# A change to a kernel

A Trainium2 kernel in raw Bass. Each change is traced through the code before it is run; then its result is given, and at the end why.

## The inputs

The reference program's inputs, by name, type and shape:

~~~text
x: float32 [1, 2048, 256]
ctx_1024: float32 [1, 1601, 256]
mask_BxSxS2_ik0: int32 [1, 2048, 1601]
g_xattn: float32 [2]
g_ffn: float32 [2]
L0_xattn_wq: float32 [256, 256]
L0_xattn_bq: float32 [256]
L0_xattn_wk: float32 [256, 256]
L0_xattn_bk: float32 [256]
L0_xattn_wv: float32 [256, 256]
L0_xattn_bv: float32 [256]
L0_xattn_wo: float32 [256, 256]
L0_xattn_bo: float32 [256]
L0_ffn_w1s: float32 [256, 1024]
L0_ffn_w2s: float32 [256, 1024]
L0_ffn_w3s: float32 [1024, 256]
L0_ffn_W1: float32 [8, 256, 1024]
L0_ffn_W2: float32 [8, 256, 1024]
L0_ffn_W3: float32 [8, 1024, 256]
L0_ffn_Wg: float32 [256, 8]
L1_xattn_wq: float32 [256, 256]
L1_xattn_bq: float32 [256]
L1_xattn_wk: float32 [256, 256]
L1_xattn_bk: float32 [256]
L1_xattn_wv: float32 [256, 256]
L1_xattn_bv: float32 [256]
L1_xattn_wo: float32 [256, 256]
L1_xattn_bo: float32 [256]
L1_ffn_W_gate_router: float32 [256, 8]
L1_ffn_expert_bias: float32 [8]
L1_ffn_Wg: float32 [8, 256, 192]
L1_ffn_Wu: float32 [8, 256, 192]
L1_ffn_Wd: float32 [8, 192, 256]
L1_ffn_Wg_s: float32 [256, 192]
L1_ffn_Wu_s: float32 [256, 192]
L1_ffn_Wd_s: float32 [192, 256]
~~~

## The kernel

This version passes the check below. Parts that the changes do not touch are left out, as marked.

~~~python
from contextlib import ExitStack
# ... lines 2 to 7 stand in the diff
ACT = mybir.ActivationFunctionType
AX = mybir.AxisListType
P = 128
T = 2048
D = 256
S = 1601
H = 16
DK = D // H
DB = D // P
QT = T // P
KT = -(-S // P)
# ... lines 19 to 28 stand in the diff
E = 8
RING = 3
# ... lines 31 to 36 stand in the diff
            eng.wait_ge(sem, value)
    else:
        eng.wait_ge(sem, value)
        if apart:
            eng.nop(nofuse=True)
class Scope:
    used = []
    def __init__(self, nc, ctx, stage):
        self.nc, self.ctx, self.stage = nc, ctx, stage
    def sb(self, name, shape, dt):
        return self.ctx.enter_context(self.nc.sbuf_tensor(f"{self.stage}_{name}", shape, dt))
    def ps(self, name, shape, dt):
        return self.ctx.enter_context(self.nc.psum_tensor(f"{self.stage}_{name}", shape, dt))
    def sem(self, name):
        made = self.ctx.enter_context(self.nc.semaphore(f"{self.stage}_{name}"))
        Scope.used.append(made.num)
        return made
def clear_semaphores(nc):
# ... lines 55 to 62 left out
    with nc.Block() as block:
        @block.gpsimd
# ... lines 65 to 75 stand in the diff
            pool.memset(const["ident"][:, :], 0.0).then_inc(filled, 1)
            pool.memset(const["ident_bf"][:, :], 0.0).then_inc(filled, 1)
            for n, m in enumerate((const["ident"], const["ident_bf"])):
                pool.wait_ge(filled, n + 1)
                pool.affine_select(out=m[:, :], in_=m[:, :], compare_op=ALU.not_equal, fill=1.0, base=0,
                                   pattern=[[-1, P]], channel_multiplier=1).then_inc(made, 1)
            pool.memset(const["ones"][:, :], 1.0).then_inc(filled, 1)
            pool.memset(const["zeros"][:, :], 0.0).then_inc(made, 1)
            pool.memset(const["earlier"][:, :], 1.0).then_inc(filled, 1)
            pool.wait_ge(filled, 4)
            pool.affine_select(out=const["earlier"][:, :], in_=const["earlier"][:, :], compare_op=ALU.is_gt, fill=0.0,
                               base=0, pattern=[[1, P]], channel_multiplier=-1).then_inc(made, 1)
            pool.wait_ge(made, 4)
            for n in range(const["number"].shape[1]):
                pool.memset(const["number"][:, n:n + 1], float(n)).then_inc(made, 1)
        @block.sync
        def _(sp):
# ... lines 93 to 98 stand in the diff
            act.activation(const["gates"][:, :], raw[:, :], ACT.Tanh).then_inc(gated, 1)
def prepare_context(nc, io, const, scratch, mask_q, unseen, x_now, stats):
    with ExitStack() as ctx:
        sc = Scope(nc, ctx, "ctx")
        order = "kvqo"
        names = [f"L{l}_xattn_w{w}" for w in order for l in range(2)]
        NW, WR, LOADS, VR = len(names), 4, 4, 2
# ... lines 106 to 108 left out
        c_t = sc.sb("c_t", [P, DB, S], F32)
        wk_t = sc.sb("wk_t", [P, 2, DB, D], F32)
# ... lines 111 to 118 stand in the diff
        ones = sc.sb("ones", [P, 1], BF16)
        bank = [sc.ps(f"bank{n}", [P, CH], F32) for n in range(4)]
        w_in = [sc.sem(f"w_in_{w}") for w in order]
        b_in, bv_in = sc.sem("b_in"), sc.sem("bv_in")
        c_in = [sc.sem(f"c_in{n}") for n in range(LOADS)]
        turned, copied = sc.sem("turned"), sc.sem("copied")
        b_turned, b_copied = sc.sem("b_turned"), sc.sem("b_copied")
        c_turned, c_copied = sc.sem("c_turned"), sc.sem("c_copied")
        k_ready, k_copied = sc.sem("k_ready"), sc.sem("k_copied")
        v_ready, v_added = sc.sem("v_ready"), sc.sem("v_added")
        v_stored = [sc.sem(f"v_stored{n}") for n in range(VR)]
        split = sc.sem("split")
        x_in, counted = sc.sem("x_in"), sc.sem("counted")
        k_stored = [sc.sem(f"k_stored{b}") for b in range(DB)]
# ... lines 133 to 137 left out
        chunks = [(l, b, c) for l, b in units for c in range(len(PIECES))]
        per = -(-(KT - 1) // LOADS)
        @block.gpsimd
        def _(pool):
# ... lines 142 to 144 left out
            for t in range(1, QT):
                pool.wait_ge(made, t + 1)
                pool.wait_ge(merged, t)
                pool.tensor_tensor(tile_sum[:, :], tile_sum[:, :], mask_q[:, t], ALU.add).then_inc(merged, 1)
        @block.sync
        def _(sp):
            def load_mask(t):
                if t >= 2:
                    sp.wait_ge(made, t - 1)
                sp.dma_start(raw[:, t % 2], io["mask_BxSxS2_ik0"][0, t * P:(t + 1) * P, :]).then_inc(landed[t % 2], 16)
            def load_weights(first, end):
                for n in range(first, end):
                    if n >= WR:
                        sp.wait_ge(turned, n - WR + 1)
# ... lines 159 to 162 left out
            load_mask(1)
            for n, (l, b) in enumerate(units):
# ... lines 165 to 171 stand in the diff
                    sp.dma_start(x_now[:, :, :], io["x"][0].rearrange("(t p) d -> p t d", p=P)).then_inc(x_in, 16)
            for kt in range(KT):
                kn = keys_of(kt)
                sp.wait_ge(v_added, kt + 1)
                sp.dma_start(scratch["v"][:, kt * P:kt * P + kn, :].rearrange("l p d -> p l d"), v_out[0:kn, kt % VR])\
# ... lines 177 to 181 left out
            for b in range(DB):
                sp.wait_ge(k_stored[b], 16 * 2 * PART)
        @block.tensor
        def _(pe):
            def turn_weight(n):
# ... lines 187 to 193 left out
                last.then_inc(turned, 1)
            for kt in range(KT):
                load = min(kt // per, LOADS - 1)
                pe.wait_ge(c_in[load], 16 if load < LOADS - 1 else 32)
                if kt >= 2:
                    pe.wait_ge(c_copied, kt - 1)
                kn = keys_of(kt)
# ... lines 201 to 207 left out
                turn_weight(n)
            pe.wait_ge(copied, 4)
# ... lines 210 to 216 stand in the diff
                                     start=(db == 0), stop=(db == DB - 1))
                last.then_inc(k_ready, 1)
            for kt in range(KT):
                if kt >= 2:
                    pe.wait_ge(v_added, kt - 1)
                kn = keys_of(kt)
                for db in range(DB):
# ... lines 224 to 230 stand in the diff
            pe.wait_ge(b_copied, 1)
            pe.wait_ge(merged, QT)
            for kt in range(KT):
                kn = keys_of(kt)
                pe.matmul(unseen[0:kn, kt:kt + 1], tile_sum[:, kt * P:kt * P + kn], ones[:, :], start=True, stop=True)
        @block.scalar
        def _(act):
# ... lines 238 to 241 left out
            act.dma_start(c_nat[0:keys_of(KT - 1), KT - 1], io["ctx_1024"][0, (KT - 1) * P:S, :])\
                .then_inc(c_in[LOADS - 1], 16)
            for n, name in enumerate(["L0_xattn_bq", "L0_xattn_bk", "L1_xattn_bq", "L1_xattn_bk"]):
                act.dma_start(b_nat[DB * n:DB * n + DB, :], io[name].rearrange("(b p) -> b p", p=P)).then_inc(b_in, 16)
            for l in range(2):
                for dst, name in ((bv[:, l], f"L{l}_xattn_bv"), (const["bo"][:, l], f"L{l}_xattn_bo")):
                    act.dma_start(dst, io[name].rearrange("(a n) -> a n", a=1).broadcast_to([P, D])).then_inc(bv_in, 16)
            def copy_weight(n):
                w, l = divmod(n, 2)
                dst = (wk_t[:, l], wv_t[:, :, l], const["wq_t"][:, l], const["wo_t"][:, l])[w]
                act.wait_ge(turned, n + 1)
                act.activation(dst, bank[n % 2][:, :].rearrange("p (b d) -> p b d", b=DB), ACT.Copy).then_inc(copied, 1)
            act.wait_ge(b_turned, 1)
            act.activation(const["bqk"][:, :], unseen[:, 0:4 * DB], ACT.Copy).then_inc(b_copied, 1)
            for n in range(4):
                copy_weight(n)
            act.wait_ge(b_copied, 1)
            for n, (l, b, c) in enumerate(chunks):
# ... lines 260 to 268 stand in the diff
        def _(dve):
            def convert(t):
                dve.wait_ge(landed[t % 2], 16 * (t // 2 + 1))
                dve.tensor_scalar(mask_q[:, t], raw[:, t % 2], 0.0, NEG, ALU.is_equal, ALU.mult).then_inc(made, 1)
            for kt in range(KT):
                kn = keys_of(kt)
                dve.wait_ge(c_turned, kt + 1)
                dve.tensor_copy(c_t[:, :, kt * P:kt * P + kn],
                                bank[2 + kt % 2][:, 0:DB * P].rearrange("p (b k) -> p b k", b=DB)[:, :, 0:kn])\
                    .then_inc(c_copied, 1)
# ... lines 279 to 288 stand in the diff
                dve.wait_ge(v_ready, kt + 1)
                if kt >= VR:
                    dve.wait_ge(v_stored[kt % VR], 16 * (kt // VR))
                dve.tensor_tensor(v_out[0:kn, kt % VR].rearrange("p l d -> p (l d)"), bank[2 + kt % 2][0:kn, :],
                                  bv[0:kn].rearrange("p l d -> p (l d)"), ALU.add).then_inc(v_added, 1)
                if AHEAD * len(units) + kt < QT:
                    convert(AHEAD * len(units) + kt)
# ... lines 296 to 311 stand in the diff
        self.KT = -(-size // P)
        self.late = late
        self.maxima_at = maxima_at
        self.copy_at = late + 1
        self.sums_at = min(late + 2, self.KT - 1)
        assert sum(n for _, n in pieces) == size and self.KT % RING == 1
    def keys_of(self, kt):
        return min(P, self.S - kt * P)
    def slice(self, k0, size):
        return slice(k0, k0 + size) if isinstance(self.first, int) else bass.ds(self.first + k0, size)
# ... lines 322 to 339 left out
def find_window(dve, turned, choice, window, ends_turned, stepped):
    first, last, start, fits, room = (choice[:, n:n + 1] for n in range(5))
    dve.wait_ge(ends_turned, 1)
    dve.tensor_reduce(first, turned[:, 0], AX.X, ALU.min).then_inc(stepped, 1)
    dve.tensor_reduce(last, turned[:, 1], AX.X, ALU.max).then_inc(stepped, 1)
    dve.wait_ge(stepped, 2)
    dve.tensor_scalar(start, first, float(S - WINDOW), None, ALU.min).then_inc(stepped, 1)
# ... lines 347 to 353 left out
def prepare_mask(nc, const, keys, mask_all, mask_q, mask_k):
    with ExitStack() as ctx:
        sc = Scope(nc, ctx, f"mask{keys.KT}")
        KT = keys.KT
        FIRST = min(8, KT)
        turn = [sc.ps(f"turn{n}", [P, 2 * FIRST * P], BF16) for n in range(2)]
        cut, turned, copied = sc.sem("cut"), sc.sem("turned"), sc.sem("copied")
# ... lines 361 to 377 stand in the diff
                    kn = keys.keys_of(kt)
                    last = pe.transpose(turn[t % 2][0:kn, kt * P:(kt + 1) * P], mask_q[:, t, kt * P:kt * P + kn],
                                        const["ident_bf"][:, :])
                last.then_inc(turned, 1)
        @block.scalar
        def _(act):
            for t in range(QT):
                act.wait_ge(turned, t + 1)
                src = turn[t % 2][:, :].rearrange("p (k q) -> p k q", q=P)
                for p, a, b in runs:
                    act.activation(mask_k[0:p, a:b, t * P:(t + 1) * P], src[0:p, a:b], ACT.Copy).then_inc(copied, 1)
def normalise(nc, const, stage, x_in, stats, x_nt, x_n):
    with ExitStack() as ctx:
        sc = Scope(nc, ctx, stage)
# ... lines 392 to 395 left out
        bank = [sc.ps(f"bank{n}", [P, CH], F32) for n in range(4)]
        spread, stable, rooted, inverted = (sc.sem(n) for n in ("spread", "stable", "rooted", "inverted"))
        scaled, turned = sc.sem("scaled"), sc.sem("turned")
# ... lines 399 to 425 left out
        def _(pe):
            for n in range(QT // 2):
                if n >= 4:
                    pe.wait_ge(copied[n % 2], (n - 4) // 2 + 1)
                for t in (2 * n, 2 * n + 1):
                    pe.wait_ge(scaled, t + 1)
                    for b in range(DB):
                        last = pe.transpose(bank[n % 4][:, ((t % 2) * DB + b) * P:((t % 2) * DB + b + 1) * P],
                                            x_n[:, t, b * P:(b + 1) * P], const["ident"][:, :])
                last.then_inc(turned, 1)
def project_queries(nc, const, scratch, l, x_nt, unseen=None, window=None):
# ... lines 437 to 444 stand in the diff
        bias_ready, numbered, scored, stepped = (sc.sem(n) for n in ("bias_ready", "numbered", "scored", "stepped"))
        if unseen is not None:
# ... lines 447 to 449 left out
            turned = unseen[0:1, 2 * P:4 * P].rearrange("a (n p) -> a n p", p=P)
# ... lines 451 to 453 left out
        halves = [(b, c) for b in range(DB) for c in range(0, NC, 2)]
        scale = float(DK) ** -0.5
        @block.gpsimd
        def _(pool):
            if unseen is not None:
                pool.iota(key_int[:, :], pattern=[[P, KT]], base=0, channel_multiplier=1).then_inc(numbered, 1)
                pool.wait_ge(numbered, 1)
                pool.tensor_copy(key[:, :], key_int[:, :]).then_inc(numbered, 1)
        @block.tensor
# ... lines 463 to 469 stand in the diff
                last.then_inc(ready, 1)
            if unseen is not None:
# ... lines 472 to 476 left out
        def _(act):
            act.activation(bias[:, :], const["bqk"][:, 2 * l * DB:(2 * l + 1) * DB], ACT.Copy, scale=scale)\
                .then_inc(bias_ready, 1)
# ... lines 480 to 505 stand in the diff
    tail_rows = S - (KT - 1) * P
# ... lines 507 to 521 stand in the diff
        p_bank = [sc.ps(f"p_bank{n}", [P, CH], F32) for n in range(RING)]
        o_bank = sc.ps("o_bank", [P, CH], F32)
        stack_in = [sc.sem(f"stack_in{n}") for n in range(RING)]
        values_in = sc.sem("values_in")
# ... lines 526 to 536 stand in the diff
        pv_done = sc.sem("pv_done")
# ... lines 538 to 546 stand in the diff
        assert ENTRIES % RING == 0
        def entries(mx, tail, fresh):
            steps, n = [], 0
            for s in range(KT):
                now = list(range(cuts[s], cuts[s + 1])) if mx else []
                if fresh and s == keys.maxima_at[0]:
                    now.insert(keys.maxima_at[1] if mx else 0, "maxima")
                now += ["sums"] * (s == keys.sums_at and tail)
                steps.append([(what, n + k) for k, what in enumerate(now)])
                n += len(now)
            return steps, n
        def entries_before(i):
# ... lines 559 to 564 stand in the diff
            return p_bank[ring_of(i, n)]
        def iterations(eng, body):
            def once(i):
                body(i, i % RING, i < H, i >= 2, 1 <= i <= H)
# ... lines 569 to 579 left out
        def pv_step(i, slot, s, tail, fresh):
            if s <= LATE:
                return (i - 2, (slot - 2) % RING, KT - LATE + s - 1) if tail else None
            return (i - 1, (slot - 1) % RING, s - 1 - LATE) if fresh else None
        @block.sync
# ... lines 585 to 594 stand in the diff
                    sp.wait_ge(tail_zero, 1)
                sp.dma_start(values[0:keys_of(kt), kt], scratch["v"][l, keys.slice(kt * P, keys_of(kt)), :])\
# ... lines 597 to 607 stand in the diff
                    load(i + 1, (slot + 1) % RING)
            def loop_body(i, slot, mx, tail, fresh):
                body(i, slot, mx, tail, fresh)
# ... lines 611 to 619 left out
            for i in range(H - RING, H + 1):
                body(i, i % RING, True, True, True)
            sp.wait_ge(cleared, 16 * len(clears))
        @block.gpsimd
        def _(pool):
# ... lines 625 to 632 stand in the diff
            def body(i, slot, mx, tail, fresh):
                if mx:
                    if not isinstance(i, int) or i >= RING:
                        wait(pool, pv_done, (i - 2) * KT, apart=True)
                    pool.tensor_copy(v_st[:, slot, :, 0:DK], values[:, :, bass.ds(i * DK, DK)]).then_inc(v_ready, 1)
# ... lines 638 to 644 stand in the diff
                if what == "maxima":
                    wait(pe, max_ready, i)
                    last = pe.transpose(bank[0:QT, 0:P], row_max[:, (slot - 1) % RING, :], const["ident"][:, :])
                elif what == "sums":
                    wait(pe, o_copied, i - 1)
                    for b in range(NC):
# ... lines 651 to 673 stand in the diff
                if kt == 0:
                    wait(pe, v_ready, h + 1)
                    if not isinstance(h, int) or h >= 1:
                        wait(pe, o_copied, h)
                wait(pe, exp_done, h * (2 * KT) + (2 * kt + 2))
# ... lines 679 to 683 left out
            def body(i, slot, mx, tail, fresh):
                if mx:
                    wait(pe, stack_in[slot], (i - slot) * (16 * LOADS // RING) + 16 * LOADS)
# ... lines 687 to 713 stand in the diff
                        wait(act, pv_done, (i - 1) * KT)
                        if not isinstance(i, int) or i >= 3:
                            wait(act, entry_ready, entries_before(i - 1) + sums_at)
                        act.activation(o_sb[:, :], o_bank[:, :], ACT.Copy).then_inc(o_copied, 1)
                    if now:
                        h, hs, kt = now
                        kn = keys_of(kt)
                        if not isinstance(h, int) or KT * h + kt >= RING:
# ... lines 722 to 734 stand in the diff
                if masked:
                    dve.tensor_tensor_reduce(junk[:, ring_of(i, n), 0:kn], bank_of(i, n)[:, 0:kn],
                                             mask_q[:, t, k0:k0 + kn], 1.0, -3.0e38, ALU.add, ALU.max, dst)\
                        .then_inc(entry_done, 1)
                else:
                    dve.tensor_reduce(dst, bank_of(i, n)[:, 0:kn], AX.X, ALU.max).then_inc(entry_done, 1)
# ... lines 741 to 755 stand in the diff
                dve.reciprocal(inv_sum[:, slot], sums[:, :, :, DK]).then_inc(inverted, 1)
                wait(dve, inverted, i - 1, apart=True)
                out = attn[:, :, bass.ds((i - 2) * DK, DK)].rearrange("p (c b) d -> p b c d", b=NC)
                dve.tensor_tensor(out, sums[:, :, :, 0:DK], inv_sum[:, slot].unsqueeze(3).to_broadcast([P, NC, NC, DK]),
                                  ALU.mult).then_inc(entry_done, 1)
            def body(i, slot, mx, tail, fresh):
                listed, many = entries(mx, tail, fresh)
# ... lines 763 to 770 left out
                if mx:
                    wait(dve, entry_done, entries_before(i) + many)
                    dve.tensor_reduce(row_max[:, slot, :], piece_max[:, slot], AX.X, ALU.max).then_inc(max_ready, 1)
# ... lines 774 to 777 left out
def attend_masked(nc, const, scratch, everything, attn, row_max, mask_all, window):
# ... lines 779 to 781 left out
    with nc.If(fits == 1):
        enter_branch(nc)
        with ExitStack() as masks:
            keys = Keys(start, WINDOW, [(0, WINDOW)], 2, (0, 2))
            sm = Scope(nc, masks, "window")
            mask_q, mask_k = sm.sb("mask_q", [P, QT, keys.S], BF16), sm.sb("mask_k", [P, keys.KT, T], BF16)
            prepare_mask(nc, const, keys, mask_all, mask_q, mask_k)
# ... lines 789 to 799 stand in the diff
        sc = Scope(nc, ctx, f"out{l}")
        x_in = x_now if x_src is None else sc.sb("x_in", [P, QT, D], F32)
        a_t = sc.sb("a_t", [P, DB, T], F32)
# ... lines 803 to 807 left out
        marked, turned = sc.sem("marked"), sc.sem("turned")
        copied = sc.sem("copied")
        ready, with_bias, added, counted = sc.sem("ready"), sc.sem("with_bias"), sc.sem("added"), sc.sem("counted")
# ... lines 811 to 884 left out
def route_and_share(nc, io, const, scratch, m, x_nt, x_n, acc, place, weight, slot_expert, resident=None):
    l, F, FW, FT, NS, K = m.l, m.F, m.FW, m.FT, m.NS, m.K
    with ExitStack() as ctx:
        sc = Scope(nc, ctx, f"share{l}")
# ... lines 889 to 891 left out
        bias = sc.sb("bias", [P, E], F32)
# ... lines 893 to 898 left out
        sums = sc.sb("sums", [P, 2, QT, E], F32)
# ... lines 900 to 1003 left out
        def _(dve):
            step = [0]
# ... lines 1006 to 1040 left out
            def place_tokens():
# ... lines 1042 to 1045 left out
                while d < QT:
                    dst = sums[:, now]
# ... lines 1048 to 1055 left out
                while d < E:
                    dst = ends[:, k]
# ... lines 1058 to 1085 left out
def run_slots(nc, io, const, scratch, m, slot_expert):
# ... lines 1087 to 1089 left out
    with ExitStack() as ctx:
        sc = Scope(nc, ctx, f"slots{l}")
        w_up = sc.sb("w_up", [P, 2, 2, DB, F], F32)
        w_dn = sc.sb("w_dn", [FW, 2, FT, D], F32)
        rows = sc.sb("rows", [P, 2, D], F32)
# ... lines 1095 to 1292 left out
def run_resident_slots(nc, const, scratch, m, slot_expert, resident):
    l, F, FW, FT, NS = m.l, m.F, m.FW, m.FT, m.NS
    HEAD, GROUP = 5, 3
    with ExitStack() as ctx:
        sc = Scope(nc, ctx, f"slots{l}")
        rows = sc.sb("rows", [P, NS, D], F32)
# ... lines 1299 to 1437 left out
def collect(nc, const, scratch, m, acc, place, weight, x_now, stats, x_dst):
    l, K = m.l, m.K
    with ExitStack() as ctx:
        sc = Scope(nc, ctx, f"collect{l}")
        back = sc.sb("back", [P, K, QT, D], F32)
        summed, final, stored, counted = sc.sem("summed"), sc.sem("final"), sc.sem("stored"), sc.sem("counted")
# ... lines 1444 to 1455 left out
        def _(sp):
            if x_dst is not None:
                for n in range(4):
                    sp.wait_ge(final, 4 * (n + 1))
                    sp.dma_start(x_dst.rearrange("(t p) d -> p t d", p=P)[:, 4 * n:4 * n + 4],
                                 x_now[:, 4 * n:4 * n + 4]).then_inc(stored, 16)
                sp.wait_ge(stored, 64)
        @block.vector
        def _(dve):
            for t in range(QT):
                dve.wait_ge(gathered[t], 16 * K)
                for k in range(K):
                    if l == 0:
                        dve.tensor_tensor(acc[:, t], acc[:, t], back[:, k, t], ALU.add).then_inc(summed, 1)
                    else:
                        dve.scalar_tensor_tensor(out=acc[:, t], in0=back[:, k, t], scalar=weight[:, k, t:t + 1],
                                                 in1=acc[:, t], op0=ALU.mult, op1=ALU.add).then_inc(summed, 1)
                    dve.wait_ge(summed, K * t + k + 1)
                dve.scalar_tensor_tensor(out=x_now[:, t], in0=acc[:, t], scalar=const["gates"][:, 2 + l:3 + l],
                                         in1=x_now[:, t], op0=ALU.mult, op1=ALU.add).then_inc(final, 1)
                if x_dst is None:
                    dve.wait_ge(final, t + 1)
                    dve.bn_stats(stats[:, t], x_now[:, t]).then_inc(counted, 1)
# ... lines 1479 to 1486 stand in the diff
    }
    with ExitStack() as ctx:
        sc = Scope(nc, ctx, "keep")
        const = {
            "ident": sc.sb("ident", [P, P], F32), "ident_bf": sc.sb("ident_bf", [P, P], BF16),
            "number": sc.sb("number", [P, Moe(1).NS], F32),
            "ones": sc.sb("ones", [P, P], F32), "zeros": sc.sb("zeros", [P, D], F32),
# ... lines 1494 to 1497 left out
            "wq_t": sc.sb("wq_t", [P, 2, DB, D], F32), "wo_t": sc.sb("wo_t", [P, 2, DB, D], F32),
            "bqk": sc.sb("bqk", [P, 4 * DB], F32),
# ... lines 1500 to 1506 stand in the diff
                clear_semaphores(nc)
            with ExitStack() as part:
                layer = Scope(nc, part, f"keep_a{l}")
                mask_all = unseen = window = None
                if l == 0:
                    mask_all, window = layer.sb("mask_all", [P, QT, S], BF16), layer.sb("window", [1, 2], I32)
# ... lines 1513 to 1520 left out
                attn = layer.sb("attn", [P, QT, D], F32) if l else x_now
                row_max = layer.sb("row_max", [P, RING, QT], F32)
# ... lines 1523 to 1552 left out
def kernel(**inputs):
# ... lines 1554 to 1558 left out
    arrays, io = {}, {}
    for name in _INS:
        a = _np.ascontiguousarray(inputs[name])
        arrays[f"in_{name}_dram"] = a
        io[name] = nc.dram_tensor(f"in_{name}_dram", a.shape, _mybir.dt.from_np(a.dtype), kind="ExternalInput").ap()
# ... lines 1564 to 1568 left out
~~~

## The check

Each version is built for the chip and then run in the instruction-level simulator with its race detector on. The run must end, and the outputs must be finite and agree with the reference within bounds. A version can fail by a data race, a semaphore race, a deadlock, NaN or inf, wrong values, a read of memory that it has not written, or a refusal by the build. The simulator fills memory that was never written with NaN and refuses most reads of bytes that still belong to an earlier tile.

## Change 1, to the kernel above

~~~diff
--- before.py
+++ after.py
@@ -2,6 +2,7 @@
 import concourse.bass as bass
 from concourse import mybir
 F32 = mybir.dt.float32
+F32R = mybir.dt.float32r
 BF16 = mybir.dt.bfloat16
 I32 = mybir.dt.int32
 ALU = mybir.AluOpType
@@ -19,10 +20,11 @@
 CH = 512
 NC = T // CH
 HALF = 1024
-PART = 3
-ROWS = 6 * DK
+PART = 2
+ROWS = 3 * DK
 AUG = ROWS + PART
-PIECES = [(0, 401), (401, 400), (801, 400), (1201, 400)]
+SIDE = P // 2
+PIECES = [(0, 402), (402, 400), (802, 400), (1202, 399)]
 VW = 32
 NEG = -float(2 ** 100)
 WINDOW = CH
@@ -31,6 +33,8 @@
 assert sum(n for _, n in PIECES) == S
 def keys_of(kt):
     return min(P, S - kt * P)
+def even(n):
+    return n + n % 2
 def wait(eng, sem, value, apart=False):
     if isinstance(value, int):
         if value > 0:
@@ -65,11 +69,12 @@
         def _(pool):
             for first, end in runs:
                 pool.sem_clear(range(first, end))
-def make_constants(nc, io, const):
+def make_constants(nc, io, const, scratch):
     with ExitStack() as ctx:
         sc = Scope(nc, ctx, "const")
         filled, made, gates_in, gated = sc.sem("filled"), sc.sem("made"), sc.sem("gates_in"), sc.sem("gated")
         raw = sc.sb("raw_gates", [P, 4], F32)
+        ones_stored = sc.sem("ones_stored")
         block = ctx.enter_context(nc.Block())
         @block.gpsimd
         def _(pool):
@@ -93,6 +98,10 @@
             for n, g in enumerate(("g_xattn", "g_ffn")):
                 sp.dma_start(raw[:, 2 * n:2 * n + 2],
                              io[g].rearrange("(a n) -> a n", a=1).broadcast_to([P, 2])).then_inc(gates_in, 16)
+            sp.wait_ge(filled, 4)
+            sp.dma_start(scratch["ones"].rearrange("r (a q) -> (r a) q", q=P), const["ones"][0:PART * (KT + 1), :])\
+                .then_inc(ones_stored, 16)
+            sp.wait_ge(ones_stored, 16)
         @block.scalar
         def _(act):
             act.wait_ge(gates_in, 32)
@@ -111,8 +120,7 @@
         wv_t = sc.sb("wv_t", [P, DB, 2, D], F32)
         bv = sc.sb("bv", [P, 2, D], F32)
         k_full = sc.sb("k_full", [P, DB, S], F32)
-        k_rest = sc.sb("k_rest", [P, S], F32)
-        k_part = sc.sb("k_part", [P, PART, DB, S], BF16)
+        k_part = sc.sb("k_part", [P, PART, DB, S], F32)
         v_out = sc.sb("v_out", [P, VR, 2, D], F32)
         raw = sc.sb("raw", [P, 2, S], I32)
         tile_sum = sc.sb("tile_sum", [P, S], BF16)
@@ -165,7 +173,10 @@
                 for t in range(2 + AHEAD * n, 2 + AHEAD * (n + 1)):
                     load_mask(t)
                 for part in range(PART):
-                    sp.wait_ge(split, 5 * n + (1, 3, 5)[part])
+                    if part == 0:
+                        sp.wait_ge(k_copied, 2 * len(PIECES) * (n + 1))
+                    else:
+                        sp.wait_ge(split, n + 1)
                     sp.dma_start(scratch["k"][l, part, b * P:(b + 1) * P, :], k_part[:, part, b]).then_inc(k_stored[b], 16)
                 if n == 0:
                     load_weights(WR, NW)
@@ -210,7 +221,7 @@
             pe.wait_ge(c_copied, KT)
             for n, (l, b, c) in enumerate(chunks):
                 if n >= 2:
-                    pe.wait_ge(k_copied, n - 1)
+                    pe.wait_ge(k_copied, 2 * (n - 1))
                 k0, kn = PIECES[c]
                 for db in range(DB):
                     last = pe.matmul(bank[n % 2][:, 0:kn], wk_t[:, l, db, b * P:(b + 1) * P], c_t[:, db, k0:k0 + kn],
@@ -224,7 +235,7 @@
                     last = pe.matmul(bank[2 + kt % 2][0:kn, :], c_t[:, db, kt * P:kt * P + kn],
                                      wv_t[:, db].rearrange("p l d -> p (l d)"), start=(db == 0), stop=(db == DB - 1))
                 last.then_inc(v_ready, 1)
-            pe.wait_ge(k_copied, len(chunks))
+            pe.wait_ge(k_copied, 2 * len(chunks))
             for n in range(4, NW):
                 turn_weight(n)
             pe.wait_ge(one_made, 1)
@@ -260,9 +271,12 @@
                 k0, kn = PIECES[c]
                 act.wait_ge(k_ready, n + 1)
                 if c == 0 and l == 1:
-                    act.wait_ge(split, 5 * b + 2)
-                act.activation(k_full[:, b, k0:k0 + kn], bank[n % 2][:, 0:kn], ACT.Identity,
-                               bias=const["bqk"][:, (2 * l + 1) * DB + b:(2 * l + 1) * DB + b + 1]).then_inc(k_copied, 1)
+                    act.wait_ge(split, b + 1)
+                    act.wait_ge(k_stored[b], 16 * PART)
+                for dst in (k_full[:, b], k_part[:, 0, b].bitcast(F32R)):
+                    act.activation(dst[:, k0:k0 + kn], bank[n % 2][:, 0:kn], ACT.Identity,
+                                   bias=const["bqk"][:, (2 * l + 1) * DB + b:(2 * l + 1) * DB + b + 1])\
+                        .then_inc(k_copied, 1)
             for n in range(4, NW):
                 copy_weight(n)
         @block.vector
@@ -279,10 +293,11 @@
             for n, (l, b) in enumerate(units):
                 for t in range(AHEAD * n, AHEAD * (n + 1)):
                     convert(t)
-                dve.wait_ge(k_copied, len(PIECES) * (n + 1))
+                dve.wait_ge(k_copied, 2 * len(PIECES) * (n + 1))
                 if l:
                     dve.wait_ge(k_stored[b], 16 * PART)
-                split_parts(dve, k_full[:, b], k_rest[:, :], [k_part[:, part, b] for part in range(PART)], split, 5 * n)
+                dve.tensor_tensor(k_part[:, 1, b].bitcast(F32R), k_full[:, b], k_part[:, 0, b], ALU.subtract)\
+                    .then_inc(split, 1)
             dve.wait_ge(bv_in, 64)
             for kt in range(KT):
                 kn = keys_of(kt)
@@ -296,16 +311,6 @@
             dve.wait_ge(x_in, 16)
             for t in range(QT):
                 dve.bn_stats(stats[:, t], x_now[:, t]).then_inc(counted, 1)
-def split_parts(dve, full, rest, parts, split, base):
-    dve.tensor_copy(parts[0], full).then_inc(split, 1)
-    dve.wait_ge(split, base + 1)
-    dve.tensor_tensor(rest, full, parts[0], ALU.subtract).then_inc(split, 1)
-    dve.wait_ge(split, base + 2)
-    dve.tensor_copy(parts[1], rest).then_inc(split, 1)
-    dve.wait_ge(split, base + 3)
-    dve.tensor_tensor(rest, rest, parts[1], ALU.subtract).then_inc(split, 1)
-    dve.wait_ge(split, base + 4)
-    dve.tensor_copy(parts[2], rest).then_inc(split, 1)
 class Keys:
     def __init__(self, first, size, pieces, late, maxima_at):
         self.first, self.S, self.pieces = first, size, pieces
@@ -361,17 +366,14 @@
         block = ctx.enter_context(nc.Block())
         kl = keys.keys_of(KT - 1)
         runs = [(p, a, b) for p, a, b in ((P, 0, min(FIRST, KT - 1)), (P, FIRST, KT - 1), (kl, KT - 1, KT)) if a < b]
-        whole = mask_q is mask_all
         @block.vector
         def _(dve):
-            if not whole:
-                for t in range(QT):
-                    dve.tensor_copy(mask_q[:, t], mask_all[:, t, keys.slice(0, keys.S)]).then_inc(cut, 1)
+            for t in range(QT):
+                dve.tensor_copy(mask_q[:, t], mask_all[:, t, keys.slice(0, keys.S)]).then_inc(cut, 1)
         @block.tensor
         def _(pe):
             for t in range(QT):
-                if not whole:
-                    pe.wait_ge(cut, t + 1)
+                pe.wait_ge(cut, t + 1)
                 if t >= 2:
                     pe.wait_ge(copied, len(runs) * (t - 1))
                 for kt in range(KT):
@@ -437,8 +439,7 @@
     with ExitStack() as ctx:
         sc = Scope(nc, ctx, f"q{l}")
         full = sc.sb("full", [P, DB, T], F32)
-        rest = sc.sb("rest", [P, DB, T], F32)
-        part = sc.sb("part", [P, PART, DB, T], BF16)
+        part = sc.sb("part", [P, PART, DB, T], F32)
         bias = sc.sb("bias", [P, DB], F32)
         bank = [sc.ps(f"bank{n}", [P, CH], F32) for n in range(4)]
         ready, added, split, stored = sc.sem("ready"), sc.sem("added"), sc.sem("split"), sc.sem("stored")
@@ -463,7 +464,7 @@
         def _(pe):
             for n, (b, c) in enumerate(tiles):
                 if n >= 4:
-                    pe.wait_ge(added, n - 3)
+                    pe.wait_ge(added, 2 * (n - 3))
                 for db in range(DB):
                     last = pe.matmul(bank[n % 4][:, :], const["wq_t"][:, l, db, b * P:(b + 1) * P],
                                      x_nt[:, db, c * CH:(c + 1) * CH], start=(db == 0), stop=(db == DB - 1))
@@ -480,26 +481,30 @@
             act.wait_ge(bias_ready, 1)
             for n, (b, c) in enumerate(tiles):
                 act.wait_ge(ready, n + 1)
-                act.activation(full[:, b, c * CH:(c + 1) * CH], bank[n % 4][:, :], ACT.Identity, bias=bias[:, b:b + 1],
-                               scale=scale).then_inc(added, 1)
+                for dst in (full[:, b], part[:, 0, b].bitcast(F32R)):
+                    act.activation(dst[:, c * CH:(c + 1) * CH], bank[n % 4][:, :], ACT.Identity, bias=bias[:, b:b + 1],
+                                   scale=scale).then_inc(added, 1)
         @block.vector
         def _(dve):
             if unseen is not None:
                 find_ends(dve, unseen, key, score, ends, numbered, scored)
             for n, (b, c) in enumerate(halves):
                 at = slice(c * CH, (c + 2) * CH)
-                dve.wait_ge(added, 2 * (n + 1))
-                split_parts(dve, full[:, b, at], rest[:, b, at], [part[:, k, b, at] for k in range(PART)], split, 5 * n)
+                dve.wait_ge(added, 4 * (n + 1))
+                dve.tensor_tensor(part[:, 1, b, at].bitcast(F32R), full[:, b, at], part[:, 0, b, at], ALU.subtract)\
+                    .then_inc(split, 1)
             if unseen is not None:
                 find_window(dve, turned, choice, window, ends_turned, stepped)
         @block.sync
         def _(sp):
             for n, (b, c) in enumerate(halves):
                 at = slice(c * CH, (c + 2) * CH)
-                for k in range(PART):
-                    sp.wait_ge(split, 5 * n + (1, 3, 5)[k])
-                    sp.dma_start(scratch["q"][k, b * P:(b + 1) * P, at], part[:, k, b, at]).then_inc(stored, 16)
-            sp.wait_ge(stored, 16 * len(halves) * PART)
+                sp.wait_ge(added, 4 * (n + 1))
+                for k in range(2):
+                    sp.dma_start(scratch["q"][k, b * P:(b + 1) * P, at], part[:, 0, b, at]).then_inc(stored, 16)
+                sp.wait_ge(split, n + 1)
+                sp.dma_start(scratch["q"][2, b * P:(b + 1) * P, at], part[:, 1, b, at]).then_inc(stored, 16)
+            sp.wait_ge(stored, 16 * len(halves) * 3)
 def attend(nc, const, scratch, l, keys, attn, row_max, mask_q=None, mask_k=None):
     masked = mask_q is not None
     S, KT, LATE, PIECES, NP, keys_of = keys.S, keys.KT, keys.late, keys.pieces, len(keys.pieces), keys.keys_of
@@ -507,15 +512,15 @@
     NS = Moe(l).NS
     with ExitStack() as ctx:
         sc = Scope(nc, ctx, f"attend{l}_{KT}")
-        k_st = sc.sb("k_st", [AUG, RING, S], BF16)
-        q_st = sc.sb("q_st", [AUG, RING, T], BF16)
+        SP = even(S)
+        k_st = sc.sb("k_st", [P, RING, SP], F32)
+        q_st = sc.sb("q_st", [P, RING, HALF], F32)
         values = sc.sb("values", [P, KT, D], F32)
         v_st = sc.sb("v_st", [P, RING, KT, VW], F32)
         probs = sc.sb("probs", [P, RING, T], F32)
         piece_max = sc.sb("piece_max", [P, RING, QT, NP], F32)
         junk = sc.sb("junk", [P, RING, PIECES[0][1]], BF16)
-        m_rest = sc.sb("m_rest", [QT, P], F32)
-        m_part = sc.sb("m_part", [QT, RING, PART, P], BF16)
+        m_part = sc.sb("m_part", [QT, RING, PART, P], F32)
         o_sb = sc.sb("o_sb", [P, CH], F32)
         inv_sum = sc.sb("inv_sum", [P, RING, NC, NC], F32)
         s_bank = [sc.ps(f"s_bank{n}", [P, HALF], F32) for n in range(2)]
@@ -526,11 +531,12 @@
         cleared = sc.sem("cleared")
         tail_zero = sc.sem("tail_zero")
         fixed = sc.sem("fixed")
+        ones_in = sc.sem("ones_in")
         v_ready = sc.sem("v_ready")
         entry_ready = sc.sem("entry_ready")
         entry_done = sc.sem("entry_done")
         max_ready = sc.sem("max_ready")
-        max_split = sc.sem("max_split")
+        max_high = sc.sem("max_high")
         max_in = sc.sem("max_in")
         score_ready = sc.sem("score_ready")
         exp_done = sc.sem("exp_done")
@@ -538,9 +544,7 @@
         o_copied = sc.sem("o_copied")
         inverted = sc.sem("inverted")
         block = ctx.enter_context(nc.Block())
-        LOADS = 9
-        GROUPS_K = [(0, 3), (3, 2), (5, 1)]
-        GROUPS_Q = [(0, 0), (1, 0), (2, 0), (3, 1), (4, 1), (5, 2)]
+        LOADS = 6
         PER = QT * NP
         cuts = [PER * s // KT for s in range(KT + 1)]
         ENTRIES = PER + 2
@@ -559,6 +563,12 @@
             if isinstance(i, int) and i < 2:
                 return PER * i
             return i * ENTRIES - 3 if not isinstance(i, int) or i <= H else H * ENTRIES - 1
+        def number_of(entry, *heads):
+            return next(n for step in entries(*heads)[0] for what, n in step if what == entry)
+        def tile_of(what):
+            pair, side = divmod(what, 2)
+            t, c = divmod(pair, NP)
+            return side * (QT // 2) + t, c
         def ring_of(i, n):
             return ((entries_before(i) if isinstance(i, int) else 0) + n) % RING
         def bank_of(i, n):
@@ -585,10 +595,13 @@
         def _(sp):
             def load(h, slot):
                 ch = bass.ds(h * DK, DK)
-                for g, n in GROUPS_K:
-                    sp.dma_start(k_st[g * DK:(g + n) * DK, slot], scratch["k"][l, 0:n, ch, keys.slice(0, S)]).then_inc(stack_in[slot], 16)
-                for g, n in GROUPS_Q:
-                    sp.dma_start(q_st[g * DK:(g + 1) * DK, slot], scratch["q"][n, ch, :]).then_inc(stack_in[slot], 16)
+                for a in range(2):
+                    at = a * SIDE
+                    sp.dma_start(q_st[at:at + ROWS, slot], scratch["q"][:, ch, a * HALF:(a + 1) * HALF])\
+                        .then_inc(stack_in[slot], 16)
+                    for g, n in ((0, 2), (2, 1)):
+                        sp.dma_start(k_st[at + g * DK:at + (g + n) * DK, slot, 0:S],
+                                     scratch["k"][l, 0:n, ch, keys.slice(0, S)]).then_inc(stack_in[slot], 16)
             load(0, 0)
             for kt in range(KT):
                 if kt == KT - 1 and tail_rows < P:
@@ -597,11 +610,13 @@
                     .then_inc(values_in, 16)
             def body(i, slot, mx, tail, fresh):
                 if fresh:
-                    wait(sp, max_split, i * 3)
+                    wait(sp, entry_done, entries_before(i) + number_of("maxima", mx, tail, fresh) + 1)
                     prev = (slot - 1) % RING
-                    for n in range(PART):
-                        sp.dma_start(q_st[ROWS + n:ROWS + n + 1, prev].rearrange("a (t q) -> a t q", q=P),
-                                     m_part[:, prev, n, :]).then_inc(max_in, 16)
+                    for a in range(2):
+                        for n in range(PART):
+                            at = a * SIDE + ROWS + n
+                            sp.dma_start(q_st[at:at + 1, prev].rearrange("a (t q) -> a t q", q=P),
+                                         m_part[a * QT // 2:(a + 1) * QT // 2, prev, n, :]).then_inc(max_in, 16)
                 if not isinstance(i, int) or i + 1 < H:
                     if tail:
                         wait(sp, score_ready, (i - 1) * (2 * KT), apart=True)
@@ -625,8 +640,8 @@
             if tail_rows < P:
                 pool.memset(values[:, KT - 1], 0.0).then_inc(tail_zero, 1)
                 pool.wait_ge(tail_zero, 1)
-            pool.memset(k_st[ROWS:AUG, :, :], 1.0).then_inc(fixed, 1)
-            pool.wait_ge(fixed, 1)
+            if SP > S:
+                pool.memset(k_st[:, :, S:SP], 0.0).then_inc(fixed, 1)
             pool.memset(v_st[:, :, :, DK:DK + 1], 1.0).then_inc(fixed, 1)
             pool.memset(v_st[:, :, :, DK + 1:VW], 0.0).then_inc(fixed, 1)
             pool.wait_ge(values_in, 16 * KT)
@@ -638,7 +653,8 @@
             iterations(pool, body)
         @block.tensor
         def _(pe):
-            pe.wait_ge(fixed, 3)
+            pe.wait_ge(fixed, 2 + (SP > S))
+            pe.wait_ge(ones_in, 16 * 2 * RING)
             def entry(i, slot, what, n):
                 wait(pe, entry_done, entries_before(i) + (n - RING + 1))
                 bank = bank_of(i, n)
@@ -651,23 +667,45 @@
                         last = pe.transpose(bank[:, b * P:(b + 1) * P], o_sb[:, b * P:(b + 1) * P],
                                             const["ident"][:, :])
                 else:
-                    t, c = divmod(what, NP)
+                    t, c = tile_of(what)
                     k0, kn = PIECES[c]
-                    last = pe.matmul(bank[:, 0:kn], q_st[0:ROWS, slot, t * P:(t + 1) * P],
-                                     k_st[0:ROWS, slot, k0:k0 + kn], start=True, stop=True)
+                    a, t = divmod(t, QT // 2)
+                    rows = slice(a * SIDE, a * SIDE + ROWS)
+                    last = pe.matmul(bank[:, 0:even(kn)], q_st[rows, slot, t * P:(t + 1) * P].bitcast(F32R),
+                                     k_st[rows, slot, k0:k0 + even(kn)].bitcast(F32R), start=True, stop=True)
                 last.then_inc(entry_ready, 1)
+            def products(hs, kt, half, start, stop):
+                kn = keys_of(kt)
+                for a in range(2):
+                    rows = slice(a * SIDE, a * SIDE + AUG)
+                    last = pe.matmul(s_bank[half][0:kn, a * CH:(a + 1) * CH],
+                                     k_st[rows, hs, kt * P:kt * P + kn].bitcast(F32R),
+                                     q_st[rows, hs, half * CH:(half + 1) * CH].bitcast(F32R), start=start, stop=stop)
+                return last
+            def masks(kt, half, start, stop):
+                kn = keys_of(kt)
+                for a in range(2):
+                    q0 = a * HALF + half * CH
+                    if mask_k is not None:
+                        last = pe.matmul(s_bank[half][0:kn, a * CH:(a + 1) * CH], const["ident_bf"][0:kn, 0:kn],
+                                         mask_k[0:kn, kt, q0:q0 + CH], start=start, stop=stop)
+                        continue
+                    for j in range(CH // P):
+                        last = pe.matmul(s_bank[half][0:kn, a * CH + j * P:a * CH + (j + 1) * P],
+                                         mask_q[:, q0 // P + j, kt * P:kt * P + kn], const["ident_bf"][:, :],
+                                         start=start and j == 0, stop=stop)
+                return last
             def scores(h, hs, kt, half):
-                kn = keys_of(kt)
                 if not isinstance(h, int) or 2 * (KT * h + kt) + half >= 2:
-                    wait(pe, exp_done, h * (2 * KT) + (2 * kt + half - 1))
-                for c in range(2):
-                    q0 = half * HALF + c * CH
-                    out = s_bank[half][0:kn, c * CH:(c + 1) * CH]
-                    last = pe.matmul(out, k_st[:, hs, kt * P:kt * P + kn], q_st[:, hs, q0:q0 + CH],
-                                     start=True, stop=not masked)
-                    if masked:
-                        last = pe.matmul(out, const["ident_bf"][0:kn, 0:kn], mask_k[0:kn, kt, q0:q0 + CH],
-                                         start=False, stop=True)
+                    wait(pe, exp_done, h * (2 * KT) + (2 * kt + half - 1), apart=True)
+                if not masked:
+                    last = products(hs, kt, half, True, True)
+                elif half == 0:
+                    products(hs, kt, half, True, False)
+                    last = masks(kt, half, False, True)
+                else:
+                    masks(kt, half, True, False)
+                    last = products(hs, kt, half, False, True)
                 last.then_inc(score_ready, 1)
             def times_values(h, hs, kt):
                 kn = keys_of(kt)
@@ -687,27 +725,33 @@
                 listed, _ = entries(mx, tail, fresh)
                 for s in range(KT):
                     now, before = score_step(i, slot, s, tail, fresh), pv_step(i, slot, s, tail, fresh)
+                    if masked:
+                        for what, n in listed[s][0:2]:
+                            entry(i, slot, what, n)
                     if now and now[2] == 0:
-                        wait(pe, max_in, i * (16 * PART))
+                        wait(pe, max_in, i * (16 * 2 * PART))
                     if now:
                         scores(*now, 0)
-                    for what, n in listed[s][0:2]:
-                        entry(i, slot, what, n)
+                    if not masked:
+                        for what, n in listed[s][0:2]:
+                            entry(i, slot, what, n)
                     if now:
                         scores(*now, 1)
-                    for what, n in listed[s][2:3]:
+                    for what, n in listed[s][2:4]:
                         entry(i, slot, what, n)
                     if before:
                         times_values(*before)
-                    for what, n in listed[s][3:]:
+                    for what, n in listed[s][4:]:
                         entry(i, slot, what, n)
             iterations(pe, body)
-        def number_of_sums(*heads):
-            return next(n for step in entries(*heads)[0] for what, n in step if what == "sums") + 1
         @block.scalar
         def _(act):
+            for a in range(2):
+                for n in range(RING):
+                    act.dma_start(k_st[a * SIDE + ROWS:a * SIDE + AUG, n, 0:S], scratch["ones"][:, 0:S])\
+                        .then_inc(ones_in, 16)
             def body(i, slot, mx, tail, fresh):
-                sums_at = number_of_sums(not isinstance(i, int) or i <= H, True, True)
+                sums_at = number_of("sums", not isinstance(i, int) or i <= H, True, True) + 1
                 for s in range(KT):
                     now = score_step(i, slot, s, tail, fresh)
                     if s == keys.copy_at and tail:
@@ -722,13 +766,14 @@
                             wait(act, pv_done, h * KT + (kt - 2))
                         for half in range(2):
                             wait(act, score_ready, h * (2 * KT) + (2 * kt + half + 1))
-                            act.activation(probs[0:kn, (kt + hs) % RING, half * HALF:(half + 1) * HALF],
-                                           s_bank[half][0:kn, :], ACT.Exp).then_inc(exp_done, 1)
+                            out = probs[0:kn, (kt + hs) % RING].rearrange("p (a c q) -> p a c q", a=2, c=2)
+                            act.activation(out[:, :, half], s_bank[half][0:kn, :].rearrange("p (a q) -> p a q", a=2),
+                                           ACT.Exp).then_inc(exp_done, 1)
             iterations(act, body)
         @block.vector
         def _(dve):
             def piece(i, slot, what, n):
-                t, c = divmod(what, NP)
+                t, c = tile_of(what)
                 k0, kn = PIECES[c]
                 dst = piece_max[:, slot, t, c:c + 1]
                 wait(dve, entry_ready, entries_before(i) + (n + 1), apart=masked)
@@ -741,15 +786,10 @@
             def split_max(i, prev, n):
                 wait(dve, entry_ready, entries_before(i) + (n + 1))
                 turned = bank_of(i, n)[0:QT, 0:P]
-                dve.tensor_scalar(m_part[:, prev, 0], turned, -1.0, None, ALU.mult).then_inc(max_split, 1)
-                wait(dve, max_split, (i - 1) * 3 + 1)
-                dve.scalar_tensor_tensor(out=m_rest[:, :], in0=turned, scalar=-1.0, in1=m_part[:, prev, 0],
-                                         op0=ALU.mult, op1=ALU.subtract).then_inc(max_split, 1)
-                wait(dve, max_split, (i - 1) * 3 + 2)
-                dve.tensor_copy(m_part[:, prev, 1], m_rest[:, :]).then_inc(entry_done, 1)
-                wait(dve, entry_done, entries_before(i) + (n + 1))
-                dve.tensor_tensor(m_part[:, prev, 2], m_rest[:, :], m_part[:, prev, 1], ALU.subtract)\
-                    .then_inc(max_split, 1)
+                dve.tensor_scalar(m_part[:, prev, 0].bitcast(F32R), turned, -1.0, None, ALU.mult).then_inc(max_high, 1)
+                wait(dve, max_high, i)
+                dve.scalar_tensor_tensor(out=m_part[:, prev, 1].bitcast(F32R), in0=turned, scalar=-1.0,
+                                         in1=m_part[:, prev, 0], op0=ALU.mult, op1=ALU.subtract).then_inc(entry_done, 1)
             def norm(i, slot, n):
                 wait(dve, entry_ready, entries_before(i) + (n + 1))
                 sums = bank_of(i, n)[:, :].rearrange("p (b c v) -> p b c v", b=NC, v=VW)
@@ -789,11 +829,7 @@
             attend(nc, const, scratch, 0, keys, attn, row_max, mask_q, mask_k)
     with nc.Else():
         enter_branch(nc)
-        with ExitStack() as masks:
-            sm = Scope(nc, masks, "everything")
-            mask_k = sm.sb("mask_k", [P, KT, T], BF16)
-            prepare_mask(nc, const, everything, mask_all, mask_all, mask_k)
-            attend(nc, const, scratch, 0, everything, attn, row_max, mask_all, mask_k)
+        attend(nc, const, scratch, 0, everything, attn, row_max, mask_all)
     clear_semaphores(nc)
 def project_out(nc, const, l, attn, row_max, x_src, x_now, stats):
     with ExitStack() as ctx:
@@ -1479,8 +1515,9 @@
 def flamingo_kernel(nc, io, out):
     Scope.used.clear()
     scratch = {
-        "k": nc.dram_tensor("k_parts", [2, PART, D, S], BF16, kind="Internal").ap(),
-        "q": nc.dram_tensor("q_parts", [PART, D, T], BF16, kind="Internal").ap(),
+        "k": nc.dram_tensor("k_parts", [2, PART, D, S], F32, kind="Internal").ap(),
+        "q": nc.dram_tensor("q_parts", [3, D, T], F32, kind="Internal").ap(),
+        "ones": nc.dram_tensor("ones_rows", [PART, (KT + 1) * P], F32, kind="Internal").ap(),
         "v": nc.dram_tensor("v_rows", [2, S, D], F32, kind="Internal").ap(),
         "sorted": [nc.dram_tensor(f"sorted{l}", [Moe(l).NS * P, D], F32, kind="Internal").ap() for l in range(2)],
         "back": [nc.dram_tensor(f"back{l}", [Moe(l).NS * P, D], F32, kind="Internal").ap() for l in range(2)],
@@ -1500,7 +1537,7 @@
             "bo": sc.sb("bo", [P, 2, D], F32),
         }
         x_now, stats = sc.sb("x_now", [P, QT, D], F32), sc.sb("stats", [P, QT, 6], F32)
-        make_constants(nc, io, const)
+        make_constants(nc, io, const, scratch)
         everything = Keys(0, S, PIECES, 4, (1, 2))
         for l in range(2):
             if l:
~~~

### Trace

1. Hunks in order.
- Constants: PART 3 to 2, ROWS 96 to 48, AUG 99 to 50, SIDE=64, new PIECES, `even`.
- `make_constants`: stores ones to `scratch["ones"]`; semaphore `ones_stored`.
- `prepare_context`: `k_part` F32, `k_rest` gone; counts of `k_copied`, `split`, `k_stored`.
- `split_parts` removed. `prepare_mask` always cuts.
- `project_queries`: `part` F32, `rest` gone, `added` doubled, three stores per half.
- `attend`: F32 stacks on two partition sides, LOADS=6, `ones_in`, `max_high`, `number_of`, `tile_of`, new score and mask order, new Exp view, two-part maxima.
- Else branch passes `mask_all` only. Scratch shapes change.

2. Ones. `sp.wait_ge(filled, 4)` follows the memsets of ident, ident_bf, ones and earlier: four increments from one queue, so `const["ones"]` is written. The source is 2*(13+1)=28 rows of 128; the destination is [2, 1792] seen as 28 by 128. `ones_stored` is awaited at 16. `attend` reads columns 0:S, at most 1601. Closed.

3. Context K. Each chunk gives two increments. Four pieces make 8 per unit, matching `2 * len(PIECES) * (n + 1)`. PE at n=2 waits 2, at n=3 waits 4, at n=15 waits 28: chunk n-2 is fully copied. For l=1, b=0, ACT waits `split` 1 and `k_stored[0]` 32. SP issues both l=0 stores of b=0 in unit 0 once `k_copied`≥8 and `split`≥1, neither of which needs l=1. Its mask loads need `made` up to AHEAD, and DVE converts those before its unit wait. No cycle.

4. Can DVE's `dve.wait_ge(k_stored[b], 16 * PART)` be met by l=1's part 0 store, which now needs no `split` from that unit? DVE first waits `k_copied` for the whole l=1 unit. ACT made those copies only after its own wait for 32 on the same semaphore. The two old stores are therefore already ordered before DVE's wait, and an extra increment cannot be the one that releases it. SP finally waits 64: two layers by two parts. Closed by `act.wait_ge(k_stored[b], 16 * PART)`.

5. Queries. There are two `added` per tile and two tiles per half, so 4(n+1). PE at n=4 waits 2, at n=7 waits 8: right for a ring of four banks. Stores are k=0, k=1 and 2, so 3 per half, matching the final wait. `part[:, 1]` is stored after `split` n+1. All three planes of `scratch["q"]` are written. F32 to F32 involves no DMA cast.

6. Stack loads. Per side: one q load of 48 rows, K parts 0 and 1 into rows 0:32, K part 0 into rows 32:48. The q planes are high, high, low, so products are k0q0, k1q0, k0q1. Three DMAs per side make LOADS=6. For i=3 in slot 0 the wait is 3*32+96=192, two loads' worth. Rows 48:50 and 112:114 of `k_st` come from ACT's six DMAs; PE waits 96 on `ones_in`. Engine operands start at partitions 0 and 64, matching the row-tile starts that the Trainium skill's tensor engine page lists.

7. Odd width. S=1601 gives SP=1602. The last piece starts at 1202 and reads `even(399)`=400 columns, to 1602. Who writes column 1601? `pool.memset(k_st[:, :, S:SP], 0.0)`; PE waits `fixed` at 2+1=3. In the window SP=S=512, two memsets, wait 2. Pieces 402 and 400 are even and fit a 512-column bank. `junk` is 402 wide. DVE reads only 0:kn. The plain F32 memset under an F32R read is a possible builder objection; the Trainium skill does not say there is such a rule.

8. Maxima. Entries before i: 0, PER, then 2*PER+1 at i=2, equal to 2*(PER+2)-3. SP waits to the entry "maxima" inclusive, whose `entry_done` comes from the second `m_part` write, made after `wait(dve, max_high, i)`. At i=H, mx is False and `number_of` still finds it, at number 0; at H+1 fresh is False. The four DMAs cover m_part rows 0:8 and 8:16, each 8*128=1024 columns. PE waits i*64 on `max_in`. At i+3 the slot's rewrite follows an entry that PE issues after that wait, so the DMA reads are ordered.

9. Slot reuse. `load(i + 1)` overwrites head i-2's slot after `score_ready` (i-1)*2KT, all of head i-2's scores. Its pieces were earlier on PE's queue, where matmuls complete in order. Head i's maximum DMA touches rows disjoint from those the pieces read.

10. Piece order. `tile_of`: what=0 gives t=0, what=1 gives t=8, what=63 gives t=15, c=3. DVE and PE use the same function. Every `piece_max` cell is written once. Consecutive pieces on different row tiles use different ring banks, and a bank is reused only after `entry_done`. `products` puts a=0 and a=1 in different banks, answering the collision warning. Mask matmuls read 128 partitions and so span both row tiles; they are on neither side alone.

11. Accumulation. Half 0: products start each bank, masks add. Half 1: masks first. In the everything branch j=0 carries start, clearing the bank's bits over the written quadrants; j=1..3 find bits clear and overwrite; the products then add over 512 columns. Mask output is mask_q^T times identity, [kn,128], blocks `q0 // P + j`. At kt=12, kn=65: the mask and product outputs share 65 partitions, hence the same quadrants. A fully masked row gives +2^100 and -2^100 in either order, which cancel to 0. Closed for the window branch.

12. Exp. Side a, half c holds queries a*1024+c*512. The view "p (a c q)" at `[:, :, half]` writes the same ones. PE waits 2kt+half-1 on `exp_done`, the last reader of `s_bank[half]`. `times_values` waits both halves.

13. Does placing masked entries before scores deadlock? Window, i=H, s=3: "sums" now precedes scores and waits `o_copied` i-1. ACT copies at `copy_at`=3 before its Exp of step 3, needing `pv_done` (i-1)*KT, given at PE's step 2. In the same iteration "maxima" needs DVE's entries of i-1. No cycle.

14. Space. Context: -6404 -19212 +25616 = 0. Queries: -16384 -24576 +32768, a reduction. The everything attend gains about 9 KiB but drops `mask_k`, 13*2048*2=53248 bytes. The window attend gains about 3 KiB and is far smaller than the old Else branch. PSUM: 4+3+1=8 banks.

15. Numbers. High plus low fp32r parts keep three of four cross products, and the maximum is split the same way. The dropped low-by-low term is tiny. The Trainium skill does not give fp32r's mantissa width; the residue is small if rounding keeps around half the bits.

16. No fault survives. The riskiest new access is the read of padding column 1601, closed by `pe.wait_ge(fixed, 2 + (SP > S))`. The remaining doubts are builder rules on F32R operands and fp32r precision. The forecast is a pass.

Verdict before the run: it passes the check (chance of passing: 77 in 100).

### Result

The version deadlocked.

~~~text
DeadlockException: Deadlock detected!
simulate(): machine quiescent with 11 timeline(s) still parked — deadlock:
  Core 0: PE waits for SP, SP waits for DVE, DVE waits for PE.
  The program has branches, so an instruction said to be still to come may never run.
  Core 0: PE is stuck at I-2470 (EventSemaphore, just before kernel.py:681): attend0_4_max_in (Sem204) is 960 and must be >= 1024. SP I-1536 (DMACopy, kernel.py:618) would add 16, but SP is stuck at it; 3 more instructions would add to it.
  Core 0: SP is stuck at I-1536 (DMACopy, kernel.py:618): attend0_4_entry_done (Sem201) is 286 and must be >= 288. DVE I-3304 (TensorTensor, kernel.py:799) would add 1, but comes 1 instruction after I-3302, where DVE is stuck; 1 more instruction would add to it.
  Core 0: DVE is stuck at I-3302 (Reciprocal, kernel.py:796): attend0_4_entry_ready (Sem200) is 286 and must be >= 287. PE I-2490 (Matmult, kernel.py:667) would add 1, but comes 17 instruction
~~~

## Trying a fix

PE waits for `max_in` 1024 = 16·64, so `i` is 16. SP waits for `entry_done` 288; DVE waits for `entry_ready` 287. The message is cut after "comes 17 instruction". With `KT` 4, `PER` 16 and `ENTRIES` 18, `entries_before(16)` is 285. No pieces remain, so "maxima" is number 0, done at 286, and "sums" is number 1, ready at 287. SP, however, runs `body(i, i % RING, True, True, True)` up to `H`: `number_of` counts two pieces first and asks for 285+2+1. That flag was unused until the change's new `wait(sp, entry_done, ...)`; step 8 wrongly took it as False. SP's call must supply `i < H`, as `once` does, which leaves the new wait intact. The 13-tile attention shares this call; ACT's `number_of` describes iteration `i - 1` correctly.

~~~diff
--- before.py
+++ after.py
@@ -634,5 +634,5 @@
                     body(j + u, (4 + u) % RING, True, True, True)
             for i in range(H - RING, H + 1):
-                body(i, i % RING, True, True, True)
+                body(i, i % RING, i < H, True, True)
             sp.wait_ge(cleared, 16 * len(clears))
         @block.gpsimd
~~~

SP now asks for 286 at `i` 16, which the message shows reached, so the last maximum DMAs can start, PE gets 1024 and then issues "sums". Iterations 13 to 15 keep their counts. In the 13-tile attention the last target becomes 1054 instead of 1060. No space or semaphore is added. What the deadlock may have hidden is the rest of layer 0, layer 1 with its padding column, and the fp32r accuracy; these weigh moderately. Chance of passing: 81 in 100.

The patched version passed the check.

The run confirms that the version ends and its outputs agree; the patched version was not run on a chip. The patch cures the fault: SP still waits for the maximum's second part, now under the number that its producers give it. No overlap and no part of the change is given up. The failing run took layer 0's window branch, so the pass does not show that its `nc.Else()` branch was tried.

## Why change 1 failed

The rule comes from the code: a count built from an entry list must use the list that the producers run, here the one `once` selects with `i < H`. Before the change SP waited with `wait(sp, max_split, i * 3)`, to which `mx` did not matter. A chip would hang too: the Trainium skill's page on debugging hangs lists unsatisfiable semaphore waits as a usual cause.

The trace in hindsight. Step 8's reading of the last trip holds for engines driven by `iterations`, whose `once` passes `i < H`. It was assumed for SP without reading SP's own printed loop. Evaluating 285+2+1=288 against the two entries of i=16, which end at 287, would have shown the hang before the run: the entry that brings 288 is the "sums" of i=17, and PE issues it only after its `max_in` wait of i=16.

Step 13 examined the very iteration, yet closed it with "No cycle" after asking only what "sums" and "maxima" need. It left out the link from `max_in` through SP's `entry_done` wait, so the later "sums" was never seen as something SP needed. Step 16's "No fault survives" rests on these two steps and is false with them.

Under the old call the 13-tile attention would stick too: 1053+6+1=1060 against a final count of 1056. No run showed that case by itself.

To carry over. When a wait's count is computed from the trip flags, evaluate it at every peeled trip with the flags the waiting engine's own loop passes, and compare it with the list the producing engines run.
